# A change to a kernel

A Trainium2 kernel in raw Bass. Each change is traced through the code before it is run; then its result is given, and at the end why.

## The inputs

From the reference program:

~~~python
kernel_name = 'mk_hybrid_d1_jaxref_r8_8d0e67'
~~~

The reference program's inputs, by name, type and shape:

~~~text
L0_attn_a_x: float32 [1, 2048, 256]
L0_attn_a_Wq: float32 [256, 256]
L0_attn_a_Wk: float32 [64, 256]
L0_attn_a_Wv: float32 [64, 256]
L0_attn_a_Wo: float32 [256, 256]
L0_attn_a_bo: float32 [256]
L0_attn_a_q_norm_w: float32 [16]
L0_attn_a_k_norm_w: float32 [16]
L0_attn_b_Wa: float32 [256, 256]
L0_attn_b_Wx: float32 [256, 256]
L0_attn_b_ba: float32 [256]
L0_attn_b_bx: float32 [256]
L0_attn_b_Lam: float32 [256]
L0_ffn_gate_weight: float32 [64, 256]
L0_ffn_Wg: float32 [64, 176, 256]
L0_ffn_Wu: float32 [64, 176, 256]
L0_ffn_Wd: float32 [64, 256, 176]
L0_ffn_Sg: float32 [352, 256]
L0_ffn_Su: float32 [352, 256]
L0_ffn_Sd: float32 [256, 352]
~~~

## The kernel

This version passes the check below. Parts that the changes do not touch are left out, as marked.

~~~python
from contextlib import ExitStack
import numpy as np
import concourse.bass as bass
from concourse import mybir
F32 = mybir.dt.float32
BF16 = mybir.dt.bfloat16
U32 = mybir.dt.uint32
I32 = mybir.dt.int32
ALU = mybir.AluOpType
ACT = mybir.ActivationFunctionType
AX = mybir.AxisListType
P = 128
T, C = 2048, 256
NT = T // P
CT = 4
NC = NT // CT
CW = CT * P
CH = C // P
H, G, D = 16, 4, 16
HG = H // G
QK = H + G
NPART = 6
SOFT_CAP = 50.0
E, M, CAP, TOPK, NGRP, TOPG = 64, 176, 96, 6, 8, 3
MH = M // 2
MS = 352
SMS = [(0, 128), (128, 256), (256, MS)]
SC = len(SMS)
# ... lines 29 to 39 stand in the diff
    p = np.arange(P)
    ident = np.eye(P)
    before = (p[:, None] < p[None, :]) * 1.0
    diag = np.where(p[:, None] > p[None, :], -1.0, 2.0)
    wide = np.zeros((P, 2 * P))
    wide[:, P] = 1.0
    den = np.zeros((P, P))
    for j in range(HG):
        den[VW * j + D, VW * j:VW * (j + 1)] = 1.0
    tail = np.where(p[:, None] > np.arange(NT)[None, :], np.exp(-SOFT_CAP), 0.0)
# ... lines 50 to 62 stand in the diff
    freqs = np.outer(np.arange(T, dtype=np.float32), inv.astype(np.float32))
    cs = np.stack([np.cos(freqs), np.sin(freqs)], 1).astype(np.float32)
    cs = cs.reshape(NT, P, 2, D // 2).transpose(1, 2, 0, 3)
    return np.concatenate(parts, 1).astype(np.float32), where, np.ascontiguousarray(cs)
def chunks_in(buffer, chunks):
    return len(range(buffer, chunks, NXP))
def hybrid_kernel(nc, x_d, wqkv_d, wo_d, bo_d, nw_d, gate_d, wgu_d, wd_d, sgu_d, sd_d, wab_d, bab_d,
                  const_d, cs_d, out_d, where):
    with ExitStack() as whole:
        def sem(name):
            return whole.enter_context(nc.semaphore(name))
# ... lines 74 to 80 stand in the diff
        X = keep("X", [P, NT, C])
        xnT = keep("xnT", [P, CH, CW])
        st = keep("st", [P, CT, 6])
# ... lines 84 to 88 left out
        consts = keep("consts", [P, const_d.shape[1]])
        identb = keep("identb", [P, P], BF16)
        def const(name):
            return consts[:, where[name][0]:where[name][1]]
# ... lines 93 to 96 left out
        def norm_chunk(dve, n, c, xn_buf, waits=()):
# ... lines 98 to 103 left out
            dve.tensor_scalar(ve[:], mv[:, :, 1], LN_EPS, None, ALU.add)
            dve.drain()
            dve.tensor_scalar(rstd[:].bitcast(I32), ve[:].bitcast(I32), -0.5, float(0x5F3759DF), ALU.mult, ALU.add)
# ... lines 107 to 142 left out
        cleared, weights2_loaded, out_stored = map(sem, ("cleared", "weights2_loaded", "out_stored"))
# ... lines 144 to 149 left out
        dispatched = [sem(f"dispatched{i}") for i in range(NXP)]
        stored = [sem(f"stored{i}") for i in range(NXP)]
        last_index, last_rows, last_stored = map(sem, ("last_index", "last_rows", "last_stored"))
        w_ld = [sem(f"expert_weights{i}") for i in range(EU)]
        x_ld = [sem(f"expert_inputs{i}") for i in range(2)]
        xt_psum, xt_ready, gu_psum, gate_tanh, act_ready, down_psum, out_copied, meta_ready = map(
            sem, ("xt_psum", "xt_ready", "gu_psum", "gate_tanh", "act_ready", "down_psum", "out_copied", "meta_ready"))
        y_sent = [sem(f"y_sent{i}") for i in range(EU)]
        y_ld = [sem(f"y_loaded{i}") for i in range(CT)]
        o95_loaded, sum_psum, combined = map(sem, ("o95_loaded", "sum_psum", "combined"))
        xr_ready, xrT_psum, xrT_ready, gates_psum, gates_tanh, decay_ready, square_ready = map(
            sem, ("xr_ready", "xrT_psum", "xrT_ready", "gates_psum", "gates_tanh", "decay_ready", "square_ready"))
        root_ready, input_ready, state_ready, state_psum, x3_ready, lam_abs, lam_exp = map(
            sem, ("root_ready", "input_ready", "state_ready", "state_psum", "x3_ready", "lam_abs", "lam_exp"))
        with ExitStack() as ctx:
# ... lines 165 to 172 left out
            parts = sb("parts", [P, CT, QK, NPART, D], BF16)
# ... lines 174 to 178 left out
            KT = sb("KT", [NPART * D, G, T], BF16)
            V = sb("V", [P, G, NT + 1, VW])
            Vst = sb("Vst", [P, NT + 1, VW])
# ... lines 182 to 184 left out
            xn = [sb("xn0", [P, CT, C])]
            zero = sb("zero", [P, ZW])
            block = ctx.enter_context(nc.Block())
            @block.sync
            def _(sp):
                sp.dma_start(X[:], x_d.rearrange("(i p) c -> p i c", p=P)).then_inc(x_loaded, 16)
                sp.dma_start(consts[:], const_d).then_inc(c_loaded, 16)
                sp.dma_start(wqkv[:], wqkv_d).then_inc(w_loaded, 16)
                sp.dma_start(cs[:], cs_d).then_inc(w_loaded, 16)
                sp.dma_start(nw[:], nw_d).then_inc(w_loaded, 16)
                sp.wait_ge(presets, 3)
                for j in range(HG):
                    sp.dma_start(wo[VW * j:VW * j + D, :, :], wo_d[:, j, :, :]).then_inc(bo_loaded, 16)
# ... lines 198 to 206 stand in the diff
                pool.memset(half[:], 0.5).then_inc(setup, 1)
                pool.memset(wo[:], 0.0).then_inc(presets, 1)
                pool.memset(V[:], 0.0).then_inc(presets, 1)
                pool.wait_ge(presets, 2)
                pool.memset(V[:, :, 0:NT, D:D + 1], 1.0).then_inc(presets, 1)
                pool.memset(zero[:], 0.0).then_inc(zero_ready, 1)
# ... lines 213 to 227 left out
            def _(pe):
# ... lines 229 to 247 left out
                for c in range(NC):
# ... lines 249 to 263 left out
                    with pe.Fori(0, G) as g:
# ... lines 265 to 268 left out
                        def scores(s):
                            for pr in range(2):
                                u = 2 * s + pr
                                pe.wait_ge(tanh_done, ubase + (u - 2 if u >= 3 else 0) + 1)
                                for hh in range(2):
                                    last = pe.matmul(PS[:, 2 * (u % 3) + hh, cols(s):CW],
                                                     KT[:, g, s * P:(s + 1) * P],
                                                     QT[:, g * HG + 2 * pr + hh, cols(s):CW], start=True, stop=True)
                                last.then_inc(scores_ready, 1)
# ... lines 278 to 293 left out
                        tail = const("tail")[:, CT * c:CT * (c + 1)].unsqueeze(2).to_broadcast([P, CT, P])
# ... lines 295 to 300 left out
                    for g in range(G):
                        pe.wait_ge(av_copied, c * G + g + 1 + 1)
                        pe.matmul(PS[:, g, :], const("den"), av[:, g, :], start=True, stop=True).then_inc(den_psum, 1)
# ... lines 304 to 348 left out
            def _(dve):
# ... lines 350 to 352 left out
                dve.tensor_copy(identb[:], const("ident"))
# ... lines 354 to 373 left out
                dve.tensor_copy(V[:, :, NT, :], PS[:, 0, 0:G * VW].rearrange("p (g d) -> p g d", g=G)).then_inc(sums_ready, 1)
                def rotate(c):
                    q = qk[:, CT * c:CT * (c + 1), :, :]
                    flat = q.rearrange("p r h d -> p (r h) d")
# ... lines 378 to 381 left out
                    dve.tensor_reduce(ss[:], raf, AX.X, ALU.add).then_inc(squares_ready, 1)
# ... lines 383 to 389 left out
                    for which, h0, h1 in ((0, 0, H), (1, H, QK)):
                        def table(kind, d0, d1):
# ... lines 392 to 426 left out
                for c in range(NC):
# ... lines 428 to 434 left out
                            dve.tensor_tensor(blk, blk, const("diag").unsqueeze(1).to_broadcast([P, HG, P]), ALU.min)\
# ... lines 436 to 457 left out
                    dve.tensor_tensor(xc, xc, PS[:, 4:6, :].rearrange("p b n -> p (b n)"), ALU.add).then_inc(x1_ready, 1)
        wgate = keep("wgate", [P, CH, E])
        sgu = keep("sgu", [P, CH, 2 * MS])
        sd = keep("sd", [P, SC, C])
        wab = keep("wab", [P, CH, 2 * C])
        bab = keep("bab", [P, 3, CH])
        WGU = keep("WGU", [P, EU, CH, 2 * M])
        WD = keep("WD", [MH, EU, 2, C])
        XE = keep("XE", [CAP, 2, EH, RW])
        XT = keep("XT", [P, 2, EH, CH, CAP])
        gth = keep("gth", [MH, 2, 2 * CAP])
        gta = keep("gta", [MH, 2 * CAP])
        ha = keep("ha", [MH, 2, 2, CAP])
# ... lines 471 to 477 stand in the diff
        onesb = keep("onesb", [P, P], BF16)
        xp = [keep(f"xp{i}", [P, CT, RW]) for i in range(NXP)]
        didx = [keep(f"didx{i}", [P, CT, TOPK], U32) for i in range(NXP)]
# ... lines 481 to 489 left out
        selb = keep("selb", [P, CT, E], BF16)
        wsel = keep("wsel", [P, CT, E])
# ... lines 492 to 498 stand in the diff
        runlast = keep("runlast", [E, 2])
        lidx = keep("lidx", [E, 1], U32)
        lrow = keep("lrow", [E, RW])
# ... lines 502 to 504 left out
        xr = keep("xr", [P, CT, C])
# ... lines 506 to 515 left out
        def _(sp):
            for dst, src in ((wgate, gate_d), (sgu, sgu_d), (sd, sd_d), (wab, wab_d), (bab, bab_d)):
                sp.dma_start(dst[:], src).then_inc(weights2_loaded, 16)
            def weights(i):
                q, e = i % EU, i % E
                if i >= EU:
                    sp.wait_ge(down_psum, i - EU + 1)
                sp.dma_start(WGU[:, q, :, :], wgu_d[e]).then_inc(w_ld[q], 16)
                sp.dma_start(WD[:, q, :, :], wd_d[e]).then_inc(w_ld[q], 16)
            def inputs(f, h):
                n = f * NH + h
                if n >= 2:
                    sp.wait_ge(xt_psum, n - 1)
                    sp.wait_ge(meta_ready, 2 * (n - 1))
                sp.dma_start(XE[:, h % 2, :, :], buf_e[f][:, EH * h:EH * (h + 1), :]).then_inc(x_ld[h % 2], 16)
            def store_rows(k):
                sp.wait_ge(rows_ready, k + 1)
                sp.dma_start(xn_d.rearrange("(i p) c -> p i c", p=P)[:, (k % NC) * CT:(k % NC + 1) * CT, :],
                             xp[k % NXP][:, :, 0:C]).then_inc(stored[k % NXP], 16)
            def last_slots(f):
                sp.wait_ge(last_rows, 16 * (f + 1))
                sp.dma_start(buf_d[f].rearrange("(e s) c -> e s c", s=CAP)[:, CAP - 1, :], lrow[:]).then_inc(last_stored, 16)
            def experts(f):
# ... lines 539 to 561 stand in the diff
            for c in range(NC):
                store_rows(c)
            last_slots(0)
            experts(0)
# ... lines 566 to 587 stand in the diff
                f, b = k // NC, k % NXP
                pool.wait_ge(rows_ready, k + 1)
                pool.wait_ge(routed, k + 1)
                for r in range(CT):
                    for j in range(TOPK):
                        pool.indirect_dma_start(
                            out=buf_d[f], out_offset=bass.IndirectOffsetOnAxis(ap=didx[b][:, r, j:j + 1], axis=0),
                            in_=xp[b][:, r, :], in_offset=None, bounds_check=E * CAP - 1, oob_is_err=False)\
                            .then_inc(dispatched[b], 16)
            def last_slot(f):
                for b in range(NXP):
# ... lines 599 to 602 left out
                pool.indirect_dma_start(out=lrow[:, 0:C], out_offset=None, in_=xn_d,
                                        in_offset=bass.IndirectOffsetOnAxis(ap=lidx[:], axis=0),
                                        bounds_check=T - 1, oob_is_err=False).then_inc(last_rows, 16)
            def slot_meta(f, h):
                n = f * NH + h
                s = n % 4
                pool.wait_ge(x_ld[h % 2], 16 * (n // 2 + 1))
                if n >= 4:
                    for j in range(EH):
# ... lines 612 to 631 stand in the diff
                slot_meta(f, 1)
                for h in range(NH):
                    for j in range(EH):
                        send(f, EH * h + j)
                    if h + 2 < NH:
# ... lines 637 to 643 left out
        def _(pe):
            pe.wait_ge(weights2_loaded, 80)
            def turn_rows(k):
                pe.wait_ge(rows_ready, k + 1)
                if k >= NC:
                    pe.wait_ge(xrT_ready, k - NC + 1)
                elif k:
                    pe.wait_ge(rowsT_ready, k)
                for h in range(CH):
                    for r in range(CT):
                        last = pe.transpose(PS[:, T0 + h, r * P:(r + 1) * P], xp[k % NXP][:, r, h * P:(h + 1) * P], const("ident"))
                last.then_inc(rowsT_psum, 1)
            def logits(k):
                pe.wait_ge(rowsT_ready, k + 1)
                if k:
                    pe.wait_ge(last_taken, k)
                    pe.wait_ge(wov_copied, k)
                for r in range(CT):
                    for h in range(CH):
                        last = pe.matmul(PS[:, LG, r * E:(r + 1) * E], xnT[:, h, r * P:(r + 1) * P], wgate[:, h, :],
                                         start=(h == 0), stop=(h == CH - 1))
                last.then_inc(logits_psum, 1)
            def shared_in(k, m):
                lo, hi = SMS[m]
                if m:
                    pe.wait_ge(shared_act, k * SC + m)
                elif k:
                    pe.wait_ge(shared_added, k)
                for j in range(2):
                    for h in range(CH):
                        last = pe.matmul(PS[0:hi - lo, S0 + j, :], sgu[:, h, MS * j + lo:MS * j + hi],
                                         xnT[:, h, :], start=(h == 0), stop=(h == CH - 1))
                last.then_inc(shared_psum, 1)
            def shared_down(k):
                pe.wait_ge(shared_act, k * SC + SC)
                for r in range(CT):
                    for m in range(SC):
                        w = SMS[m][1] - SMS[m][0]
                        last = pe.matmul(PS[:, S0 + r // 2, (r % 2) * C:(r % 2 + 1) * C], sact[0:w, m, r * P:(r + 1) * P],
                                         sd[0:w, m, :], start=(m == 0), stop=(m == SC - 1), skip_group_check=True)
                last.then_inc(shared_out, 1)
            def place(k):
                pe.wait_ge(sel_ready, k + 1)
                if k:
                    pe.wait_ge(placed, k)
                for r in range(CT):
                    for j in range(r + 1):
                        pe.matmul(PS[:, PL, r * E:(r + 1) * E], onesb[:] if j < r else tri[:], selb[:, j, :],
                                  start=(j == 0), stop=(j == r), skip_group_check=True)
                for j in range(CT):
                    last = pe.matmul(PS[:, PL, CT * E:(CT + 1) * E], onesb[:], selb[:, j, :], start=(j == 0), stop=(j == CT - 1),
                                     skip_group_check=True)
                last.then_inc(place_psum, 1)
            def turn_over(k):
                pe.wait_ge(tw_ready, k + 1)
                pe.wait_ge(shifted_ready, k + 1)
# ... lines 700 to 714 stand in the diff
                pe.wait_ge(last_taken, NC * (f + 1))
                pe.wait_ge(wov_copied, NC * (f + 1))
                if f:
                    pe.wait_ge(x3_ready, NC)
                def turn(h):
                    n = f * NH + h
# ... lines 721 to 723 left out
                    for j in range(EH):
                        for hh in range(CH):
                            last = pe.transpose(PS[:, 2 * (h % 2) + j // 2, ((j % 2) * CH + hh) * CAP:((j % 2) * CH + hh + 1) * CAP],
                                                XE[:, h % 2, j, hh * P:(hh + 1) * P], const("ident")[0:CAP, 0:CAP])
                    last.then_inc(xt_psum, 1)
                def gate_up(e):
                    i, h = f * E + e, e // EH
                    pe.wait_ge(w_ld[e % EU], 32 * (i // EU + 1))
                    pe.wait_ge(xt_ready, f * NH + h + 1)
                    if i >= 2:
                        pe.wait_ge(act_ready, i - 1)
                    for j in range(4):
                        for hh in range(CH):
                            last = pe.matmul(PS[0:MH, 4 + e % 2, j * CAP:(j + 1) * CAP], WGU[:, e % EU, hh, MH * j:MH * (j + 1)],
                                             XT[:, h % 2, e % EH, hh, :], start=(hh == 0), stop=(hh == CH - 1))
                    last.then_inc(gu_psum, 1)
                def down(e):
# ... lines 741 to 744 left out
                    for m in range(2):
                        last = pe.matmul(PS[0:CAP, 6 + e % 2, 0:C], ha[:, e % 2, m, :], WD[:, e % EU, m, :],
# ... lines 747 to 749 left out
                for e in range(E):
                    gate_up(e)
                    if e % EH == 1 and e // EH + 1 < NH:
                        turn(e // EH + 1)
# ... lines 754 to 756 left out
            def combine(f, c):
                n = NC * f + c
                if c:
                    if f:
                        pe.wait_ge(combined, n)
                    else:
                        pe.wait_ge(x3_ready, c)
                else:
                    pe.wait_ge(xt_ready, NH * (f + 1))
                    pe.wait_ge(o95_loaded, 16 * (f + 1))
# ... lines 767 to 777 stand in the diff
                else:
                    pe.wait_ge(xt_ready, NH)
                for h in range(CH):
                    for r in range(CT):
                        last = pe.transpose(PS[:, T0 + h, r * P:(r + 1) * P], xr[:, r, h * P:(h + 1) * P], const("ident"))
# ... lines 783 to 785 left out
                for n, j in enumerate(GATES):
                    if n >= 2:
                        pe.wait_ge(gates_tanh, 4 * c + n - 1)
                    for h in range(CH):
# ... lines 790 to 808 stand in the diff
        @block.scalar
        def _(act):
            act.wait_ge(lam_abs, 1)
            act.activation(lam[:, 1, :], lam[:, 0, :], ACT.Exp, scale=-1.0).then_inc(lam_exp, 1)
            def turned_rows(k):
                act.wait_ge(rowsT_psum, k + 1)
                if k:
                    act.wait_ge(shared_psum, k * SC)
                act.activation(xnT[:], PS[:, T0:T0 + 2, :], ACT.Copy).then_inc(rowsT_ready, 1)
            def scores(k):
                act.wait_ge(shifted_ready, k + 1)
                act.activation(ex[:], ex[:], ACT.Exp).then_inc(exps_ready, 1)
            def shared(k, m):
                n = k * SC + m
                w = SMS[m][1] - SMS[m][0]
                act.wait_ge(shared_psum, n + 1)
                if n >= 2:
                    act.wait_ge(shared_act, n - 1)
                act.activation(sth[0:w, n % 2, :], PS[0:w, S0, :], ACT.Tanh, scale=0.5).then_inc(shared_tanh, 1)
            def over_weights(k):
                f, c = k // NC, k % NC
                act.wait_ge(tw_psum, k + 1)
# ... lines 831 to 843 stand in the diff
                    act.wait_ge(xt_psum, n + 1)
                    for i in range(2):
                        last = act.activation(XT[:, h % 2, 2 * i:2 * i + 2, :, :].rearrange("p a h s -> p (a h s)"),
                                              PS[:, 2 * (h % 2) + i, 0:4 * CAP], ACT.Copy)
                    last.then_inc(xt_ready, 1)
                def gate(e):
# ... lines 850 to 853 left out
                    act.activation(gth[:, e % 2, :], PS[0:MH, 4 + e % 2, 0:2 * CAP], ACT.Tanh, scale=0.5).then_inc(gate_tanh, 1)
                def out(e):
                    i = f * E + e
                    n, j = i // EH, i % EH
                    if j == 0:
                        act.wait_ge(meta_ready, 2 * (n + 1))
                    if i >= EU:
                        act.wait_ge(y_sent[i % EU], 16 * (i // EU))
                    act.wait_ge(down_psum, i + 1)
                    act.activation(ob[:, i % EU, :], PS[0:CAP, 6 + e % 2, 0:C], ACT.Copy,
                                   scale=wslot[:, n % 4, j:j + 1]).then_inc(out_copied, 1)
                turned(0)
                for e in range(E):
                    gate(e)
                    if e % EH == 1 and e // EH + 1 < NH:
                        turned(e // EH + 1)
# ... lines 870 to 876 stand in the diff
                    act.wait_ge(gates_psum, 4 * c)
                act.activation(xrT[:], PS[:, T0:T0 + 2, :], ACT.Copy).then_inc(xrT_ready, 1)
                if c:
                    act.wait_ge(state_ready, c)
                for n, j in enumerate(GATES):
                    act.wait_ge(gates_psum, 4 * c + n + 1)
                    act.activation((ra_ if j < 2 else ia_)[:, j % 2, :], PS[:, A0 + n % 2, :], ACT.Tanh, scale=0.5,
                                   bias=lam[:, 4 + j // 2, j % 2:j % 2 + 1]).then_inc(gates_tanh, 1)
                act.wait_ge(gates_tanh, 4 * c + 4)
# ... lines 886 to 899 stand in the diff
        def _(dve):
            dve.tensor_copy(tri[:], const("before"))
            dve.memset(onesb[:], 1.0)
# ... lines 903 to 908 stand in the diff
            dve.tensor_scalar(lam[:, 4, :], bab[:, 0, :], 0.5, None, ALU.mult)
            dve.tensor_scalar(lam[:, 5, :], bab[:, 1, :], 0.5, None, ALU.mult)
            def lambdas():
                dve.wait_ge(lam_exp, 1)
                chain = [lambda: dve.tensor_scalar(lam[:, 2, :], lam[:, 1, :], 2.0, None, ALU.add),
                         lambda: dve.reciprocal(lam[:, 2, :], lam[:, 2, :]),
                         lambda: dve.tensor_tensor(lam[:, 1, :], lam[:, 1, :], lam[:, 2, :], ALU.mult),
                         lambda: dve.tensor_tensor(lam[:, 2, :], lam[:, 1, :], lam[:, 1, :], ALU.mult),
                         lambda: dve.tensor_scalar(lam[:, 3, :], lam[:, 2, :], 1 / 17, 1 / 15, ALU.mult, ALU.add)]
                for step in chain:
                    step()
                    dve.drain()
                for d in (13, 11, 9, 7, 5, 3, 1):
                    dve.tensor_tensor(lam[:, 3, :], lam[:, 3, :], lam[:, 2, :], ALU.mult)
                    dve.drain()
                    dve.tensor_scalar(lam[:, 3, :], lam[:, 3, :], 1.0 / d, None, ALU.add)
                    dve.drain()
                dve.scalar_tensor_tensor(lam[:, 1, :], lam[:, 1, :], 2.0, lam[:, 3, :], ALU.mult, ALU.mult)
                dve.tensor_scalar(lam[:, 2, :], L, -1.0, 0.0, ALU.mult, ALU.max)
                dve.drain()
                dve.tensor_tensor(lam[:, 1, :], lam[:, 1, :], lam[:, 2, :], ALU.add)
                dve.drain()
                dve.tensor_scalar(lam[:, 6, :], lam[:, 1, :], -4.0, None, ALU.mult)
                dve.drain()
            def bcast(ap, axis, shape):
                return ap.unsqueeze(axis).to_broadcast(shape)
# ... lines 935 to 955 left out
            def norm_rows(k):
                b = k % NXP
                statistics(k % NC)
                if k >= NXP:
                    dve.wait_ge(dispatched[b], 16 * CT * TOPK * (k // NXP))
                    dve.wait_ge(stored[b], 16 * (k // NXP))
                    dve.wait_ge(rowsT_psum, k - NXP + 1)
                for r in range(CT):
                    last = normed(k % NC, r, xp[b][:, r, 0:C])
                last.then_inc(rows_ready, 1)
            def shared(k, m):
                n = k * SC + m
                w = SMS[m][1] - SMS[m][0]
                dve.wait_ge(shared_tanh, n + 1)
                if m == 0 and k:
                    dve.wait_ge(shared_out, k)
                dve.drain()
                dve.scalar_tensor_tensor(sta[0:w, :], sth[0:w, n % 2, :], 1.0, PS[0:w, S0, :], ALU.add, ALU.mult)
                dve.drain()
                dve.scalar_tensor_tensor(sact[0:w, m, :], PS[0:w, S0 + 1, :], 0.5, sta[0:w, :], ALU.mult, ALU.mult)\
                   .then_inc(shared_act, 1)
            def shared_add(k):
                c = k % NC
                dve.wait_ge(shared_out, k + 1)
                xc = X[:, CT * c:CT * (c + 1), :].rearrange("p r n -> p (r n)")
                dve.tensor_tensor(xc, xc, PS[:, S0:S0 + 2, :].rearrange("p b n -> p (b n)"), ALU.add).then_inc(shared_added, 1)
                dve.drain()
            def shift(k):
                dve.wait_ge(logits_psum, k + 1)
                lg = PS[:, LG, 0:CT * E].rearrange("p (r e) -> p r e", r=CT)
                dve.tensor_reduce(red[:], lg, AX.X, ALU.max)
                dve.drain()
                dve.tensor_tensor(ex[:], lg, bcast(red[:], 2, [P, CT, E]), ALU.subtract).then_inc(shifted_ready, 1)
            def choose(k):
# ... lines 990 to 1012 left out
                dve.memset(w8[:, :, TOPK:8], -5.0)
# ... lines 1014 to 1020 left out
                dve.tensor_tensor(wsel[:], ex[:], bcast(rsum[:], 2, [P, CT, E]), ALU.mult)
                dve.drain()
                dve.tensor_tensor(wsel[:], wsel[:], selb[:], ALU.mult)
            def destinations(k):
                b, c = k % NXP, k % NC
# ... lines 1026 to 1030 left out
                dve.tensor_tensor(slot[:], PS[:, PL, 0:CT * E].rearrange("p (r e) -> p r e", r=CT), bcast(run[:], 1, [P, CT, E]), ALU.add)
                dve.drain()
                dve.tensor_tensor(run[:], run[:], PS[:, PL, CT * E:(CT + 1) * E], ALU.add).then_inc(placed, 1)
                dve.scalar_tensor_tensor(nov[:], slot[:], CAP - 1.5, selb[:], ALU.is_lt, ALU.mult)
# ... lines 1035 to 1050 stand in the diff
                dve.tensor_tensor(tw[:, :, 0:E], wsel[:], xp[b][:, :, C:C + E], ALU.subtract).then_inc(tw_ready, 1)
            def last_tokens(k):
                dve.wait_ge(tw_psum, k + 1)
                dve.tensor_reduce(runlast[:, 1:2], PS[E:2 * E, LG, :], AX.X, ALU.max).then_inc(last_taken, 1)
                dve.drain()
                dve.tensor_tensor(runlast[:, 0:1], runlast[:, 0:1], runlast[:, 1:2], ALU.max)
                dve.drain()
                if k % NC == NC - 1:
                    dve.tensor_scalar(lidx[:], runlast[:, 0:1], -1.0, 0.0, ALU.add, ALU.max).then_inc(last_index, 1)
            def experts(f):
                for e in range(E):
# ... lines 1062 to 1066 left out
                    dve.scalar_tensor_tensor(gta[:], gth[:, e % 2, :], 1.0, bank[:, 0:2 * CAP], ALU.add, ALU.mult)
                    dve.drain()
                    dve.scalar_tensor_tensor(ha[:, e % 2, :, :].rearrange("p m s -> p (m s)"), bank[:, 2 * CAP:4 * CAP], 0.5,
                                             gta[:], ALU.mult, ALU.mult).then_inc(act_ready, 1)
                    dve.drain()
            def combine(f, c):
                dve.wait_ge(sum_psum, CT * (NC * f + c + 1))
# ... lines 1074 to 1094 stand in the diff
                    last = dve.tensor_tensor_scan(qa_[:, h, :], ra_[:, h, :], ia_[:, h, :], hc[:, h:h + 1], ALU.mult, ALU.add)
# ... lines 1096 to 1124 stand in the diff
def kernel(**inputs):
    import concourse.bacc as bacc
    from concourse.bass_utils import run_bass_kernel_spmd as launch
    def arr(name):
        return np.asarray(inputs["L0_" + name])
    def halves(w):
        return np.ascontiguousarray(w.T.reshape(CH, P, -1).transpose(1, 0, 2))
    table, where, cs = constants()
    Wg, Wu, Wd = arr("ffn_Wg"), arr("ffn_Wu"), arr("ffn_Wd")
    laid = [
        ("x", arr("attn_a_x")[0]),
        ("wqkv", halves(np.concatenate([arr("attn_a_Wq"), arr("attn_a_Wk"), arr("attn_a_Wv")], 0))),
        ("wo", arr("attn_a_Wo").T.reshape(G, HG, D, C).transpose(2, 1, 0, 3)),
        ("bo", arr("attn_a_bo").reshape(1, C)),
        ("nw", np.broadcast_to(np.stack([arr("attn_a_q_norm_w"), arr("attn_a_k_norm_w")]), (P, 2, D))),
        ("gate", halves(arr("ffn_gate_weight"))),
        ("wgu", np.concatenate([Wg, Wu], 1).transpose(0, 2, 1).reshape(E, CH, P, 2 * M).transpose(0, 2, 1, 3)),
        ("wd", Wd.transpose(0, 2, 1).reshape(E, 2, MH, C).transpose(0, 2, 1, 3)),
        ("sgu", halves(np.concatenate([arr("ffn_Sg"), arr("ffn_Su")], 0))),
        ("sd", np.pad(arr("ffn_Sd").T, ((0, SC * P - MS), (0, 0))).reshape(SC, P, C).transpose(1, 0, 2)),
        ("wab", halves(np.concatenate([arr("attn_b_Wa"), arr("attn_b_Wx")], 0))),
        ("bab", np.stack([arr("attn_b_ba"), arr("attn_b_bx"), arr("attn_b_Lam")]).reshape(3, CH, P).transpose(2, 0, 1)),
        ("table", table),
# ... lines 1148 to 1158 left out
~~~

## The check

Each version is built for the chip and then run in the instruction-level simulator with its race detector on. The run must end, and the outputs must be finite and agree with the reference within bounds. A version can fail by a data race, a semaphore race, a deadlock, NaN or inf, wrong values, a read of memory that it has not written, or a refusal by the build. The simulator fills memory that was never written with NaN and refuses most reads of bytes that still belong to an earlier tile.

## Change 1, to the kernel above

~~~diff
--- before.py
+++ after.py
@@ -29,11 +29,14 @@
 EU = 8
 EH = 4
 NH = E // EH
-RW = C + 2 * E
+RW = C + E + 4
+VCOL = C + E
+NACC = 4
+YROWS = NACC * T + E
 NXP = 3
 BIG, YBIG = 8192.0, 16384.0
 GATES = (0, 2, 1, 3)
-ZW = 1536
+ZW = 1376
 VW = 32
 LN_EPS, RMS_EPS = 1e-5, 1e-6
 def constants():
@@ -50,13 +53,13 @@
     tail[NT:] = 0.0
     e = np.arange(E)[None, :]
     base = np.broadcast_to(BIG - CAP * e, (P, E))
-    fresh = np.broadcast_to((np.arange(CT * E) % E != 0) * 1.0, (P, CT * E))
-    lastv = np.broadcast_to(YBIG - T * TOPK - p[:, None], (P, E))
-    first = YBIG + 1.0 - TOPK * (P * np.arange(NT)[None, :] + p[:, None])
+    lastv = YBIG - (NACC * T + p[:, None] - p[:, None] % NACC)
+    ycode = YBIG - NACC * (P * np.arange(NT)[None, :] + p[:, None])
+    ybase = np.broadcast_to(YBIG + np.arange(EH)[None, :] % NACC, (P, EH))
     tok = P * np.arange(NT)[None, :] + p[:, None] + 1.0
-    parts = [ident, before, diag, wide, den, tail, base, fresh, lastv, first, tok]
+    parts = [ident, before, diag, wide, den, tail, base, lastv, ycode, ybase, tok]
     at, where = 0, {}
-    for name, a in zip(("ident", "before", "diag", "wide", "den", "tail", "base", "fresh", "lastv", "first", "tok"), parts):
+    for name, a in zip(("ident", "before", "diag", "wide", "den", "tail", "base", "lastv", "ycode", "ybase", "tok"), parts):
         where[name] = (at, at + a.shape[1])
         at += a.shape[1]
     inv = 1.0 / 10000.0 ** (np.arange(0, D, 2, dtype=np.float32) / np.float32(D))
@@ -74,7 +77,7 @@
         def keep(name, shape, dt=F32):
             return whole.enter_context(nc.sbuf_tensor(name, shape, dt))
         buf_d = [nc.dram_tensor(f"expert_in{f}", [E * CAP, RW], F32).ap() for f in range(2)]
-        y_d = [nc.dram_tensor(f"expert_out{f}", [T * TOPK + E, C], F32).ap() for f in range(2)]
+        y_d = [nc.dram_tensor(f"expert_out{f}", [YROWS, C], F32).ap() for f in range(2)]
         buf_e = [b.rearrange("(e s) c -> s e c", s=CAP) for b in buf_d]
         xn_d = nc.dram_tensor("normed", [T, C], F32).ap()
         PS = whole.enter_context(nc.psum_tensor("PS", [P, 8, 512], F32))
@@ -198,9 +201,9 @@
                 sp.dma_start(wo[D:D + 1, 0, :], bo_d).then_inc(bo_loaded, 16)
                 sp.wait_ge(zero_ready, 1)
                 for f in range(2):
-                    for table, rows in ((buf_d[f], E * CAP), (y_d[f], T * TOPK)):
-                        flat = table[0:rows, :].rearrange("(p a) c -> p (a c)", p=P).rearrange("p (n z) -> p n z", z=ZW)
-                        sp.dma_start(flat, zero[:].unsqueeze(1).to_broadcast([P, flat.shape[1], ZW])).then_inc(cleared, 16)
+                    for table, width in ((buf_d[f], 4 * RW), (y_d[f], ZW)):
+                        flat = table.rearrange("r c -> (r c)").rearrange("(p n z) -> p n z", p=P, z=width)
+                        sp.dma_start(flat, zero[:, 0:width].unsqueeze(1).to_broadcast([P, flat.shape[1], width])).then_inc(cleared, 16)
                 sp.wait_ge(cleared, 64)
             @block.gpsimd
             def _(pool):
@@ -471,7 +474,8 @@
         ob = keep("ob", [CAP, EU, C])
         wslot = keep("wslot", [CAP, 4, EH])
         yidx = keep("yidx", [CAP, 4, EH], U32)
-        GB = keep("GB", [P, CT, TOPK * C])
+        ycode = keep("ycode", [CAP, EH])
+        GB = keep("GB", [P, CT, NACC * C])
         O95 = keep("O95", [E, C])
         WovT = keep("WovT", [E, T])
         tri = keep("tri", [P, P], BF16)
@@ -492,7 +496,6 @@
         slot = keep("slot", [P, CT, E])
         nov = keep("nov", [P, CT, E])
         val = keep("val", [P, CT, E])
-        cnt = keep("cnt", [P, CT, E])
         v8 = keep("v8", [P, CT, 8])
         tw = keep("tw", [P, CT, 2 * E])
         run = keep("run", [P, E])
@@ -539,23 +542,23 @@
                 for b in range(NXP):
                     sp.wait_ge(dispatched[b], 16 * CT * TOPK * chunks_in(b, NC * (f + 1)))
                 sp.wait_ge(last_stored, 16 * (f + 1))
-                for h in range(2):
+                for h in range(3):
                     inputs(f, h)
                 for e in range(EU, E):
+                    if e % EH == 1 and e // EH + 1 < NH:
+                        inputs(f, e // EH + 1)
                     weights(f * E + e)
-                    if e % EH == EH - 1:
-                        inputs(f, e // EH)
             def results(f, c):
                 n = NC * f + c
                 if c == 0:
                     for q in range(EU):
                         sp.wait_ge(y_sent[q], 16 * (E // EU) * (f + 1))
-                    sp.dma_start(O95[:], y_d[f][T * TOPK:T * TOPK + E, :]).then_inc(o95_loaded, 16)
+                    sp.dma_start(O95[:], y_d[f][NACC * T:YROWS, :]).then_inc(o95_loaded, 16)
                 for r in range(CT):
                     if n:
                         sp.wait_ge(sum_psum, CT * (n - 1) + r + 1)
                     i = CT * c + r
-                    sp.dma_start(GB[:, r, :], y_d[f][TOPK * P * i:TOPK * P * (i + 1), :].rearrange("(p k) c -> p (k c)", k=TOPK))\
+                    sp.dma_start(GB[:, r, :], y_d[f][NACC * P * i:NACC * P * (i + 1), :].rearrange("(p k) c -> p (k c)", k=NACC))\
                       .then_inc(y_ld[r], 16)
             for q in range(EU):
                 weights(q)
@@ -566,22 +569,26 @@
             results(0, 0)
             for q in range(EU):
                 weights(E + q)
+            for c in range(1, NC):
+                results(0, c)
             for c in range(NC):
-                if c < NC - 1:
-                    results(0, c + 1)
                 store_rows(NC + c)
             last_slots(1)
             experts(1)
+            results(1, 0)
+            results(1, 1)
             for c in range(NC):
-                results(1, c)
-            for c in range(NC):
+                if c + 2 < NC:
+                    results(1, c + 2)
                 sp.wait_ge(combined, NC + c + 1)
                 sp.dma_start(x_rows[:, CT * c:CT * (c + 1), :], X[:, CT * c:CT * (c + 1), :]).then_inc(out_stored, 16)
             sp.wait_ge(out_stored, 16 * NC)
         @block.gpsimd
         def _(pool):
             pool.memset(lrow[:, C:C + E], 1.0)
-            pool.tensor_copy(lrow[:, C + E:RW], const("lastv")[0:E, :])
+            pool.memset(lrow[:, VCOL:RW], 0.0)
+            pool.drain()
+            pool.tensor_copy(lrow[:, VCOL:VCOL + 1], const("lastv")[0:E, :])
             pool.drain()
             pool.wait_ge(cleared, 64)
             def dispatch(k):
@@ -612,20 +619,24 @@
                         i = (n - 4) * EH + j
                         pool.wait_ge(y_sent[i % EU], 16 * (i // EU + 1))
                 flat = XE[:, h % 2, :, :].rearrange("p j c -> p (j c)")
-                last = (EH - 1) * (RW + 1) + 1
-                w0, v0 = C + EH * h, C + E + EH * h
-                pool.tensor_copy(wslot[:, s, :], flat[:, w0:w0 + last:RW + 1]).then_inc(meta_ready, 1)
-                pool.tensor_scalar(yidx[:, s, :], flat[:, v0:v0 + last:RW + 1], -1.0, YBIG, ALU.mult, ALU.add)\
-                    .then_inc(meta_ready, 1)
+                w0 = C + EH * h
+                pool.tensor_copy(wslot[:, s, :], flat[:, w0:w0 + (EH - 1) * (RW + 1) + 1:RW + 1]).then_inc(meta_ready, 1)
+                pool.tensor_tensor(ycode[:], const("ybase")[0:CAP, :], XE[:, h % 2, :, VCOL], ALU.subtract)
+                pool.drain()
+                pool.tensor_copy(yidx[:, s, :], ycode[:]).then_inc(meta_ready, 1)
+                pool.drain()
             def send(f, e):
                 i = f * E + e
                 n, j = i // EH, i % EH
                 if j == 0:
                     pool.wait_ge(meta_ready, 2 * (n + 1))
                 pool.wait_ge(out_copied, i + 1)
+                if e >= NACC:
+                    pool.wait_ge(y_sent[(i - NACC) % EU], 16 * ((i - NACC) // EU + 1))
                 pool.indirect_dma_start(
                     out=y_d[f], out_offset=bass.IndirectOffsetOnAxis(ap=yidx[:, n % 4, j:j + 1], axis=0),
-                    in_=ob[:, i % EU, :], in_offset=None, bounds_check=T * TOPK + E - 1, oob_is_err=False)\
+                    in_=ob[:, i % EU, :], in_offset=None, bounds_check=YROWS - 1, oob_is_err=False,
+                    compute_op=ALU.add)\
                     .then_inc(y_sent[i % EU], 16)
             def experts(f):
                 slot_meta(f, 0)
@@ -700,15 +711,6 @@
                 for r in range(CT):
                     last = pe.transpose(PS[:, LG, r * P:(r + 1) * P], tw[:, r, :], const("ident"))
                 last.then_inc(tw_psum, 1)
-            def route(k):
-                turn_rows(k)
-                logits(k)
-                shared_in(k, 0)
-                shared_in(k, 1)
-                place(k)
-                shared_in(k, 2)
-                turn_over(k)
-                shared_down(k)
             def experts(f):
                 pe.wait_ge(shared_added, NC * (f + 1))
                 pe.wait_ge(placed, NC * (f + 1))
@@ -767,11 +769,11 @@
                 for r in range(CT):
                     acc = PS[:, A0 + r // 2, (r % 2) * C:(r % 2 + 1) * C]
                     pe.wait_ge(y_ld[r], 16 * (n + 1))
-                    for j in range(TOPK):
+                    for j in range(NACC):
                         pe.matmul(acc, const("ident"), GB[:, r, j * C:(j + 1) * C], start=(j == 0), stop=False, skip_group_check=True)
                     pe.matmul(acc, WovT[:, (CT * c + r) * P:(CT * c + r + 1) * P], O95[:], start=False, stop=True,
                               skip_group_check=True).then_inc(sum_psum, 1)
-            def recur(c):
+            def gates(c):
                 pe.wait_ge(xr_ready, c + 1)
                 if c:
                     pe.wait_ge(rowsT_ready, NC + c)
@@ -790,19 +792,46 @@
                         last = pe.matmul(PS[:, A0 + n % 2, :], wab[:, h, P * j:P * (j + 1)], xrT[:, h, :],
                                          start=(h == 0), stop=(h == CH - 1))
                     last.then_inc(gates_psum, 1)
+            def turn_state(c):
                 pe.wait_ge(state_ready, c + 1)
+                pe.wait_ge(gates_tanh, 4 * c + 4)
                 for r in range(CT):
                     for h in range(CH):
                         last = pe.transpose(PS[:, A0 + r // 2, (r % 2) * C + h * P:(r % 2) * C + (h + 1) * P],
                                             qa_[:, h, r * P:(r + 1) * P], const("ident"))
                 last.then_inc(state_psum, 1)
-            for c in range(NC):
-                route(c)
+            turn_rows(0)
+            logits(0)
+            for k in range(NC):
+                shared_in(k, 0)
+                shared_in(k, 1)
+                place(k)
+                shared_in(k, 2)
+                turn_over(k)
+                if k + 1 < NC:
+                    turn_rows(k + 1)
+                    logits(k + 1)
+                shared_down(k)
             experts(0)
-            for c in range(NC):
-                combine(0, c)
-                recur(c)
-                route(NC + c)
+            for c in range(NC + 1):
+                k = NC + c - 1
+                if c < NC:
+                    combine(0, c)
+                if c:
+                    turn_rows(k)
+                    logits(k)
+                    shared_in(k, 0)
+                if c < NC:
+                    gates(c)
+                if c:
+                    place(k)
+                    shared_in(k, 1)
+                    shared_in(k, 2)
+                    turn_over(k)
+                if c < NC:
+                    turn_state(c)
+                if c:
+                    shared_down(k)
             experts(1)
             for c in range(NC):
                 combine(1, c)
@@ -831,13 +860,6 @@
                 if f:
                     act.wait_ge(sum_psum, CT * (c + 1))
                 act.activation(WovT[:, CW * c:CW * (c + 1)], PS[0:E, LG, :], ACT.Copy).then_inc(wov_copied, 1)
-            def route(k):
-                turned_rows(k)
-                shared(k, 0)
-                scores(k)
-                shared(k, 1)
-                over_weights(k)
-                shared(k, 2)
             def experts(f):
                 def turned(h):
                     n = f * NH + h
@@ -870,7 +892,7 @@
                     if e:
                         out(e - 1)
                 out(E - 1)
-            def recur(c):
+            def gates(c):
                 act.wait_ge(xrT_psum, c + 1)
                 if c:
                     act.wait_ge(input_ready, c)
@@ -886,14 +908,34 @@
                 for h in range(CH):
                     last = act.activation(ra_[:, h, :], ra_[:, h, :], ACT.Exp, scale=lam[:, 6, h:h + 1], bias=lam[:, 6, h:h + 1])
                 last.then_inc(decay_ready, 1)
+            def roots(c):
                 act.wait_ge(square_ready, c + 1)
                 act.activation(qa_[:], qa_[:], ACT.Sqrt, scale=-1.0, bias=1.0).then_inc(root_ready, 1)
-            for c in range(NC):
-                route(c)
+            turned_rows(0)
+            for k in range(NC):
+                shared(k, 0)
+                scores(k)
+                shared(k, 1)
+                over_weights(k)
+                if k + 1 < NC:
+                    turned_rows(k + 1)
+                shared(k, 2)
             experts(0)
-            for c in range(NC):
-                recur(c)
-                route(NC + c)
+            for c in range(NC + 1):
+                k = NC + c - 1
+                if c:
+                    turned_rows(k)
+                    shared(k, 0)
+                    scores(k)
+                if c < NC:
+                    gates(c)
+                if c:
+                    shared(k, 1)
+                if c < NC:
+                    roots(c)
+                if c:
+                    shared(k, 2)
+                    over_weights(k)
             act.preload_act_table(ACT.Exp)
             experts(1)
         @block.vector
@@ -903,6 +945,8 @@
             dve.memset(hc[:], 0.0)
             dve.memset(gs[:, :, NGRP:2 * NGRP], -5.0)
             dve.memset(exm[:, :, E:E + 8], -5.0)
+            for b in range(NXP):
+                dve.memset(xp[b][:, :, VCOL + 1:RW], 0.0)
             dve.wait_ge(weights2_loaded, 80)
             L = bab[:, 2, :]
             dve.scalar_tensor_tensor(lam[:, 0, :], L, -1.0, L, ALU.mult, ALU.max).then_inc(lam_abs, 1)
@@ -1035,16 +1079,14 @@
                 dve.tensor_tensor(val[:], bcast(const("base"), 1, [P, CT, E]), slot[:], ALU.subtract)
                 dve.drain()
                 dve.tensor_tensor(val[:], val[:], nov[:], ALU.mult)
-                dve.tensor_tensor_scan(cnt[:].rearrange("p r e -> p (r e)"), const("fresh"), nov[:].rearrange("p r e -> p (r e)"),
-                                       0.0, ALU.mult, ALU.add)
                 dve.tensor_tensor(xp[b][:, :, C:C + E], wsel[:], nov[:], ALU.mult)
+                dve.tensor_copy(xp[b][:, :, VCOL], const("ycode")[:, CT * c:CT * (c + 1)])
                 if k:
                     dve.wait_ge(tw_psum, k)
                 dve.tensor_tensor(tw[:, :, E:2 * E], selb[:], nov[:], ALU.subtract)
                 dve.drain()
                 for r in range(CT):
                     dve.max(v8[:, r, :], val[:, r, :])
-                dve.tensor_tensor(xp[b][:, :, C + E:RW], bcast(const("first")[:, CT * c:CT * (c + 1)], 2, [P, CT, E]), cnt[:], ALU.subtract)
                 dve.drain()
                 dve.tensor_scalar(didx[b][:], v8[:, :, 0:TOPK], -1.0, BIG, ALU.mult, ALU.add).then_inc(routed, 1)
                 dve.tensor_tensor(tw[:, :, E:2 * E], tw[:, :, E:2 * E], bcast(const("tok")[:, CT * c:CT * (c + 1)], 2, [P, CT, E]), ALU.mult)
@@ -1074,21 +1116,23 @@
                 xc = X[:, CT * c:CT * (c + 1), :].rearrange("p r n -> p (r n)")
                 dve.tensor_tensor(xc, xc, PS[:, A0:A0 + 2, :].rearrange("p b n -> p (b n)"), ALU.add).then_inc(combined, 1)
                 dve.drain()
-            def recur(c):
+            def recur_rows(c):
                 statistics(c)
                 if c:
                     dve.wait_ge(xrT_psum, c)
                 for r in range(CT):
                     last = normed(c, r, xr[:, r, :])
                 last.then_inc(xr_ready, 1)
+            def recur_inputs(c):
                 dve.wait_ge(decay_ready, c + 1)
                 if c:
                     dve.wait_ge(state_psum, c)
                 dve.tensor_tensor(qa_[:], ra_[:], ra_[:], ALU.mult).then_inc(square_ready, 1)
                 dve.wait_ge(xrT_ready, c + 1)
                 dve.scalar_tensor_tensor(ia_[:], ia_[:], 1.0, xrT[:], ALU.add, ALU.mult).then_inc(input_ready, 1)
-                dve.drain()
+            def recur_states(c):
                 dve.wait_ge(root_ready, c + 1)
+                dve.drain()
                 dve.scalar_tensor_tensor(ia_[:], qa_[:], 0.5, ia_[:], ALU.mult, ALU.mult)
                 dve.drain()
                 for h in range(CH):
@@ -1096,29 +1140,53 @@
                 last.then_inc(state_ready, 1)
                 dve.drain()
                 dve.tensor_copy(hc[:], qa_[:, :, CW - 1])
+            def recur_add(c):
                 dve.wait_ge(state_psum, c + 1)
                 xc = X[:, CT * c:CT * (c + 1), :].rearrange("p r n -> p (r n)")
                 dve.tensor_tensor(xc, xc, PS[:, A0:A0 + 2, :].rearrange("p b n -> p (b n)"), ALU.add).then_inc(x3_ready, 1)
                 dve.drain()
-            def route(k, between):
-                shift(k)
-                between()
+            norm_rows(0)
+            shift(0)
+            for k in range(NC):
+                if k + 1 < NC:
+                    norm_rows(k + 1)
+                else:
+                    lambdas()
+                shared(k, 0)
                 choose(k)
-                shared(k, 0)
                 destinations(k)
                 shared(k, 1)
                 last_tokens(k)
                 shared(k, 2)
+                if k + 1 < NC:
+                    shift(k + 1)
                 shared_add(k)
-            norm_rows(0)
-            for c in range(NC):
-                route(c, (lambda: norm_rows(c + 1)) if c < NC - 1 else lambdas)
             experts(0)
-            for c in range(NC):
-                combine(0, c)
-                recur(c)
-                norm_rows(NC + c)
-                route(NC + c, lambda: None)
+            for c in range(NC + 1):
+                k = NC + c - 1
+                if c:
+                    norm_rows(k)
+                if c < NC:
+                    combine(0, c)
+                    recur_rows(c)
+                if c:
+                    shift(k)
+                    shared(k, 0)
+                    choose(k)
+                if c < NC:
+                    recur_inputs(c)
+                if c:
+                    destinations(k)
+                    shared(k, 1)
+                if c < NC:
+                    recur_states(c)
+                if c:
+                    shared(k, 2)
+                    last_tokens(k)
+                if c < NC:
+                    recur_add(c)
+                if c:
+                    shared_add(k)
             experts(1)
             for c in range(NC):
                 combine(1, c)
~~~

### Trace

1. The hunks in order.
 - Constants: RW = 256+64+4 = 324, VCOL = 320, NACC = 4, YROWS = 8256, ZW = 1376; tables `lastv` [P,1], `ycode` [P,16] and `ybase` [P,4] replace `fresh` and `first`.
 - `y_d` shape and the clearing DMAs.
 - New SBUF `ycode` [96,4]; `GB` shrinks; `cnt` is dropped.
 - SP: `inputs`, `results` and `store_rows` are reordered.
 - Pool: `lrow`, `slot_meta`, and `send` with `compute_op=ALU.add` and a `y_sent` wait.
 - PE, Act and DVE: `route`/`recur` are split and interleaved over banks T0, A0, LG, S0, PL; `xp` pad memset; VCOL copy.

2. Clearing. 8256·256 = 2113536, /128 = 16512 = 12·1376. For `buf_d`, 6144·324 = 1990656, /128 = 15552 = 12·1296, and 1296 ≤ ZW. There are still four DMAs, so `cleared` reaches 64, and the last 64 rows of `y_d`, which the add now reads, are zeroed too.

3. Row codes. A token's row holds 16384−4t; `ybase` minus it gives 4t + e%4, since e = 4h+j. An empty row holds 0 and gives at least 16384 > 8255, so it is skipped by `oob_is_err=False`. A last slot holds 16384−(8192+e−e%4) and gives 8192+e. The values are integers below 2^24, so the u32 copy is exact. The smallest token code is 16384−8188 = 8196, never confused with empty.

4. Unwritten columns? Row columns 321..323 come from `dve.memset(xp[b][:, :, VCOL + 1:RW], 0.0)`, column 320 from the new copy, and in `lrow` from the memset, a drain and the `lastv` copy. The VCOL copy precedes `routed`, with drains between; its WAR against older dispatches is covered by `norm_rows` waiting on `dispatched[b]`. All 324 columns have writers.

5. `slot_meta`. The weight slice at h=15 starts at 316 and ends at 1292 ≤ 1296. `ycode` is written, drained, copied to `yidx`, drained. `meta_ready` still rises by two, the second after XE was read, so SP's `2 * (n - 1)` still protects XE. The GpSimd operands are all SBUF, on the same partitions.

6. Accumulate races? The Trainium skill's DMA page says that an accumulate reads and later writes its destination with nothing holding the bytes, and that indices must be unique within one DMA. Within one expert each token appears once. Experts e and e' share a row only when e%4 agrees. Send 4 waits `y_sent[0]` ≥ 16; send 8 waits `y_sent[4]` ≥ 16; send 63 waits `y_sent[3]` ≥ 128 (send 59). The chain covers e−8 transitively. At f=1 the first four target another tensor. Reuse of `y_sent[i%8]` at i=64 is ordered because Act's `out` waits `y_sent[0]` ≥ 128 before `out_copied`. So one increment group at a time is pending on each semaphore.

7. Does the last `results` read follow every add? `sp.wait_ge(y_sent[q], 16 * (E // EU) * (f + 1))` asks 128 on each of eight. GB row blocks are 4·128·i, `k=NACC`, and the matmul sums four; the final block ends at 8192, O95 takes 8192:8256.

8. `inputs` order: h=0,1,2, then e=9 gives 3, e=13 gives 4, e=57 gives 15; e=61 is excluded. All sixteen appear once. `inputs(0,2)` needs `xt_psum` ≥ 1 and `meta_ready` ≥ 2, both possible with the first eight weights. `inputs(h+1)` before weights(4h+1) needs turn(h−1), after gate_up(4h−7), and slot_meta(h−1), after send 4h−9. Weights through 4h are issued, so no cycle forms.

9. SP tail. `results(0,1..3)` now precede `store_rows(4)`. `results(0,3)` needs combine(0,2). Does DVE need store 4 before that? `norm_rows(6)` needs `stored[0]` ≥ 32, which is stores 0 and 3; only `norm_rows(7)` needs store 4, and it runs at c=4, after combine 3. In the second tail `results(1,c+2)` needs combine(1,c+1), which needs `combined` from DVE only. No hang.

10. First routing loop, k=0. DVE shared(0,0) needs tanh 1, which Act does before scores. place(0) needs choose(0); shared_in(0,2) needs shared(0,1); turn_over(0) follows. turn_rows(1) needs `rowsT_ready` 1; Act's turned_rows(1) needs `shared_psum` 3, already issued. logits(1) needs `last_taken` 1 and `wov_copied` 1, both before their engines block on anything later. shared_down(0) needs shared(0,2), whose tanh follows turned_rows(1). At k=3 the guards skip the lookahead and `lambdas` runs.

11. Second loop, c=1, k=4. PE runs combine 1, turn_rows 4, logits 4, shared_in 0, gates 1, place, shared_in 1 and 2, turn_over, turn_state 1, shared_down. DVE supplies `rows_ready` 5, then `xr_ready` 2 before shift; choose gives `sel_ready`; recur_inputs waits on Act gates(1), whose PE gates need only earlier things. Act shared(4,1) then follows place; roots has `square_ready` from before destinations; shared(4,2) precedes over_weights. DVE recur_states and shared(4,2) are fed, then last_tokens, recur_add and shared_add. At c=0 only the recurrence runs; at c=4 only routing 7. Every chain ends.

12. Bank reuse. T0 alternates: `turn_rows(k)` waits `xrT_ready` k−3; `gates(c)` waits `rowsT_ready` 4+c. A0: gates(c) waits `xr_ready`, after DVE's combine read; turn_state gains `gates_tanh` 4c+4; combine(c) waits `x3_ready`. LG and S0 keep `last_taken`, `wov_copied`, `shared_added`. The definitions of T0, A0, S0, LG, PL are left out. Combine waits only for `xt_ready`, which fits A0 among banks 0..3, as T0 does for gates.

13. SBUF data under interleaving. `qa_` is rewritten after `state_psum`; `ra_` and `ia_` after `state_ready`; `xrT` after `input_ready` and `gates_psum`; `xnT` after `shared_psum`; WovT chunk after `sum_psum`. The drain moved in `recur_states` still sits before `ia_` is read. choose now runs straight into destinations at first-loop k; `wsel` is read there only after printed drains. Destinations' first lines are left out.

14. Weighing. The riskiest new access is the accumulating scatter into shared rows; the residue-by-four assignment with `pool.wait_ge(y_sent[(i - NACC) % EU], ...)` closes it. The interleave keeps each bank's waits. What remains is unseen lines and how conservatively indirect adds are checked. The forecast is that the version passes.

Verdict before the run: it passes the check (chance of passing: 80 in 100).

### Result

The version passed the check. It also gave the right result on a Trainium2 chip.

## Why change 1 passed

A near version read memory that it had not written, or went out of bounds:

~~~text
RuntimeError: Attempt to read data for sbuf tensor xp0 (id: 57) accessed memory that's potentially conflicting with
  - PR (line 169, 
~~~

From that version to this one:

~~~diff
--- before.py
+++ after.py
@@ -946,4 +946,6 @@
             dve.memset(gs[:, :, NGRP:2 * NGRP], -5.0)
             dve.memset(exm[:, :, E:E + 8], -5.0)
+            for b in range(NXP):
+                dve.memset(xp[b][:, :, VCOL + 1:RW], 0.0)
             dve.wait_ge(weights2_loaded, 80)
             L = bab[:, 2, :]
~~~

The row shrank to `RW = C + E + 4`, 324 columns. `dispatch` sends all of it: `in_=xp[b][:, r, :]`. Columns 0 to 255 come from `norm_rows`, 256 to 319 from the `wsel` times `nov` product, and 320 from the new `ycode` copy. Columns 321 to 323 have one writer in the printed code: `dve.memset(xp[b][:, :, VCOL + 1:RW], 0.0)`. It stands ahead of all routing on the vector queue, and `dispatch` waits for `routed`, which is incremented later on that queue with drains between.

The near version differs only in lacking this loop. Its run stopped at a read of `xp0`, buffer 0, "potentially conflicting with" an entry that begins `PR (line 169, ` and is then cut off. The reader is likely the first dispatch; the other party is `PR`, whose definition is not printed. The message and the checker's stated rule decide: most reads of bytes never written, or still an earlier tile's, are refused. `xp` is allocated after the inner `ExitStack`, `ctx`, closes, and line 169 falls among the left-out lines at the start of that block, so an earlier tensor's bytes are likely there.

In the printed code, the pad feeds no result: the transposes take columns 0 to 255, and `slot_meta` takes the weights and `VCOL`. The near version on a chip is not run.

The accumulating sends are the other large risk; `pool.wait_ge(y_sent[(i - NACC) % EU], ...)` orders experts sharing a row.

The trace in hindsight. Step 4 decided it: it named writers for columns 320 to 323, said that all 324 columns have one, and so named the pad memset, the line whose absence failed the near version. Step 14 ranked the accumulating scatter as the riskiest access; its counts in step 6 hold.

Step 11, "At c=0 only the recurrence runs", is false: `combine(0, 0)` runs there too. Step 12, "Combine waits only for `xt_ready`", is false: at c = 0 it also waits for `o95_loaded`, and each row waits for `y_ld[r]`. For the same reason step 9 is wrong that `combine(1,c+1)` needs `combined` only; its `y_ld[r]` comes from loads that the SP queue has already issued, so the no-hang finding stands. Step 7's 128 is the count at f = 0; at f = 1 the same wait asks 256.

Step 12's bank placing rests on left-out definitions, and step 13 leaves the first lines of `destinations` unseen. The pass reports no fault there in the simulator. The right result in the reported chip run is separate evidence and does not prove each ordering.

To carry over. When a row layout gains padding and a DMA sends the whole row, list a writer for each column, padding included, and check that it is ordered before the first send, even if no later code uses those columns.
